# Four transformer layers with context attention, MLP blocks and residual updates

A Trainium2 kernel in raw Bass, and a series of changes to it. Each change is traced through the code, then its result is given.

The kernel keeps its rows in SBUF as eight tiles of 128 tokens and passes them through an attention and MLP block (L0), two attentions and an MLP (L1), a context attention and MLP (L2), and two attentions and an MLP (L3). Each engine has its own instruction list: sync loads weights, with per-head weights going through the three-slot `ring`, and the tensor engine writes all products and transposes into the eight banks of `ps`. The scalar engine copies results out with bias, `Exp` or Gelu, the vector engine computes statistics, maxima and the residual rows, and Pool computes `rstd`, scales probabilities and adds bias rows. Most buffers have two slots chosen by the parity of tile, head or block. Only semaphores with running counts order the engines, such as `rows_done` for finished residual updates and `head_used` for finished heads.

## The inputs

The reference program's inputs, by name, type and shape:

~~~text
x: float32 [4, 256, 256]
ctx_2048: float32 [4, 64, 256]
mask_BxS2_ik0: int32 [4, 64]
mask_BxS2_bf1: bool [4, 64]
L0_xattn_q_w: float32 [256, 256]
L0_xattn_q_b: float32 [256]
L0_xattn_kv_w: float32 [256, 512]
L0_xattn_kv_b: float32 [512]
L0_xattn_out_w: float32 [256, 256]
L0_xattn_out_b: float32 [256]
L0_xattn_postnorm_w: float32 [256]
L0_xattn_mlp_w1: float32 [256, 1024]
L0_xattn_mlp_b1: float32 [1024]
L0_xattn_mlp_w2: float32 [1024, 256]
L0_xattn_mlp_b2: float32 [256]
L1_xattn_ln1_scale: float32 [256]
L1_xattn_ln1_offset: float32 [256]
L1_xattn_wq1: float32 [256, 2048]
L1_xattn_bq1: float32 [2048]
L1_xattn_wk1: float32 [256, 2048]
L1_xattn_bk1: float32 [2048]
L1_xattn_wv1: float32 [256, 2048]
L1_xattn_bv1: float32 [2048]
L1_xattn_wo1: float32 [2048, 256]
L1_xattn_bo1: float32 [256]
L1_xattn_bias_k1: float32 [1, 1, 16, 128]
L1_xattn_bias_v1: float32 [1, 1, 16, 128]
L1_xattn_ln2_scale: float32 [256]
L1_xattn_ln2_offset: float32 [256]
L1_xattn_wq2: float32 [256, 2048]
L1_xattn_bq2: float32 [2048]
L1_xattn_wk2: float32 [256, 2048]
L1_xattn_bk2: float32 [2048]
L1_xattn_wv2: float32 [256, 2048]
L1_xattn_bv2: float32 [2048]
L1_xattn_wo2: float32 [2048, 256]
L1_xattn_bo2: float32 [256]
L1_xattn_bias_k2: float32 [1, 1, 16, 128]
L1_xattn_bias_v2: float32 [1, 1, 16, 128]
L1_xattn_ln_mlp_scale: float32 [256]
L1_xattn_ln_mlp_offset: float32 [256]
L1_xattn_w_fc1: float32 [256, 1024]
L1_xattn_b_fc1: float32 [1024]
L1_xattn_w_fc2: float32 [1024, 256]
L1_xattn_b_fc2: float32 [256]
L2_xattn_ln1_w: float32 [256]
L2_xattn_ln1_b: float32 [256]
L2_xattn_q_w: float32 [256, 256]
L2_xattn_q_b: float32 [256]
L2_xattn_k_w: float32 [256, 256]
L2_xattn_k_b: float32 [256]
L2_xattn_v_w: float32 [256, 256]
L2_xattn_v_b: float32 [256]
L2_xattn_cproj_w: float32 [256, 256]
L2_xattn_cproj_b: float32 [256]
L2_xattn_ln2_w: float32 [256]
L2_xattn_ln2_b: float32 [256]
L2_xattn_fc_w: float32 [256, 1024]
L2_xattn_fc_b: float32 [1024]
L2_xattn_proj_w: float32 [1024, 256]
L2_xattn_proj_b: float32 [256]
L3_xattn_ln1_scale: float32 [256]
L3_xattn_ln1_offset: float32 [256]
L3_xattn_wq1: float32 [256, 2048]
L3_xattn_bq1: float32 [2048]
L3_xattn_wk1: float32 [256, 2048]
L3_xattn_bk1: float32 [2048]
L3_xattn_wv1: float32 [256, 2048]
L3_xattn_bv1: float32 [2048]
L3_xattn_wo1: float32 [2048, 256]
L3_xattn_bo1: float32 [256]
L3_xattn_bias_k1: float32 [1, 1, 16, 128]
L3_xattn_bias_v1: float32 [1, 1, 16, 128]
L3_xattn_ln2_scale: float32 [256]
L3_xattn_ln2_offset: float32 [256]
L3_xattn_wq2: float32 [256, 2048]
L3_xattn_bq2: float32 [2048]
L3_xattn_wk2: float32 [256, 2048]
L3_xattn_bk2: float32 [2048]
L3_xattn_wv2: float32 [256, 2048]
L3_xattn_bv2: float32 [2048]
L3_xattn_wo2: float32 [2048, 256]
L3_xattn_bo2: float32 [256]
L3_xattn_bias_k2: float32 [1, 1, 16, 128]
L3_xattn_bias_v2: float32 [1, 1, 16, 128]
L3_xattn_ln_mlp_scale: float32 [256]
L3_xattn_ln_mlp_offset: float32 [256]
L3_xattn_w_fc1: float32 [256, 1024]
L3_xattn_b_fc1: float32 [1024]
L3_xattn_w_fc2: float32 [1024, 256]
L3_xattn_b_fc2: float32 [256]
~~~

## The kernel

This version passes the check below. Parts that the changes do not touch are left out, as marked.

~~~python
import numpy as np
from contextlib import ExitStack
import concourse.bass as bass
from concourse import mybir
F32 = mybir.dt.float32
F32R = mybir.dt.float32r
I32 = mybir.dt.int32
U8 = mybir.dt.uint8
ACT = mybir.ActivationFunctionType
ALU = mybir.AluOpType
AX = mybir.AxisListType
P = 128
D = 256
DH = D // P
B = 4
S = 256
C = 64
TOK = B * S
TILES = TOK // P
H = 16
PAIRS = H // 2
HD = 16
HK = 128
F = 1024
FT = F // P
KEYS0 = S + C
VO = HD + 1
MASKED = -1.0e30
WIDTH = 4 * D
RING = 3
ATTN = [("L1", 1), ("L1", 2), ("L3", 1), ("L3", 2)]
COLS = {}
def _col(name, n):
    COLS[name] = (sum(w for _, w in COLS.values()), n)
# ... lines 35 to 60 left out
NCOLS = sum(w for _, w in COLS.values())
ROWS = ["L0_out_b", "L0_mlp_b2", "L1_b_fc2", "L2_cproj_b", "L2_proj_b", "L3_b_fc2"]
UPDATES = [("L0", TILES), ("M0", B), ("T0", TILES), ("T1", TILES), ("M1", B),
           ("L2", TILES), ("M2", B), ("T2", TILES), ("T3", TILES), ("M3", B)]
def rows_before(phase):
    n = 0
    for name, k in UPDATES:
        if name == phase:
            return n
        n += k
    return n
# ... lines 72 to 78 left out
def build(nc, t):
    ctx = ExitStack()
    with ctx:
        def sb(name, shape, dt=F32):
            return ctx.enter_context(nc.sbuf_tensor(name, shape, dt))
        def sem(name):
            return ctx.enter_context(nc.semaphore(name))
# ... lines 86 to 100 left out
        A = arena[:, 0:8192].rearrange("p (d g r s k) -> p d g r s k", d=DH, g=2, r=PAIRS, s=4)
        VW = arena[:, 8192:16384].rearrange("p (b r n) -> p b r n", b=B, r=PAIRS)
# ... lines 103 to 112 left out
        HL = sb("HL", [P, DH, 2, KEYS0 + S], F32R)
        copies = sb("copies", [P, 2, 2, P], F32R)
        KQ = sb("KQ", [P, 3, 2, KEYS0], F32R)
        kq_full = sb("kq_full", [P, 2, KEYS0])
        KC = arena[:, 5632:9728].rearrange("p (m b n) -> p m b n", m=4, b=B)
        VC = sb("VC", [P, B, PAIRS, 2, VO])
# ... lines 119 to 122 left out
        cb_round = sb("cb_round", [2, B * C + 1], F32R)
        VWb = sb("VWb", [VO, 2, D])
        bvz = sb("bvz", [P, H, VO])
        bo = sb("bo", [1, 4, D])
        ring = sb("ring", [P, RING, WIDTH])
        wp2 = ring[:, 0:2, :]
        vw2 = ring[:, 2, :].rearrange("p (w d n) -> p w d n", w=2, d=DH)
        w1 = sb("w1", [P, DH, F])
        w2 = sb("w2", [P, FT, D])
        KT = sb("KT", [P, 2, B * C + 1])
        VT = sb("VT", [P, 2, B * C])
        z = sb("z", [P, 2, 2, D])
        hT = sb("hT", [P, 2, DH, 2 * P])
        stat = sb("stat", [P, 2, 2, 6])
        mv = sb("mv", [P, 2, 2, 2])
        var = sb("var", [P, 2, 2])
        rstd = sb("rstd", [P, 2, 2])
        neg_half = sb("neg_half", [P, 2])
        sq = sb("sq", [P, D])
        PN = H * C + H + 1
# ... lines 143 to 153 left out
        ps = ctx.enter_context(nc.psum_tensor("ps", [P, 8, 512], F32))
# ... lines 155 to 183 left out
        o0_ready = sem("o0_ready")
        rinv0_ready = sem("rinv0_ready")
        w0_pool = sem("w0_pool")
        t0_ps = sem("t0_ps")
        pt0_ready = sem("pt0_ready")
        kv_ps = sem("kv_ps")
        k_ready = sem("k_ready")
        kb_ready = sem("kb_ready")
        v_ready = sem("v_ready")
        a_ps = sem("a_ps")
        a_ready = sem("a_ready")
        vw_ps = sem("vw_ps")
        vw_act = sem("vw_act")
        vw_dve = sem("vw_dve")
        head_used = sem("head_used")
        vwb_ps = sem("vwb_ps")
        vwb_ready = sem("vwb_ready")
        z_ready = sem("z_ready")
        zT_ps = sem("zT_ps")
# ... lines 203 to 232 left out
        dve_step = sem("dve_step")
        def col(name, i=0, n=1):
            at = COLS[name][0] + i
            return cols[:, at:at + n]
        HALF = H // 2 * C
# ... lines 238 to 248 left out
        JOBS = jobs()
        NJ = len(JOBS)
        NJ0 = NJ - 8
        def job_bank(n):
            return 4 + n if n < 3 else 7 if n < NJ0 else (n - NJ0) % 7
        def act_jobs(n):
            return (n + 1) // 2
        BASE_BANK = (7, 7, 4, 5)
        OUT0 = 2 * PAIRS + 4
        block = ctx.enter_context(nc.Block())
        MLPS = {"M0": ("L0", 0), "M1": ("L1", 1), "M2": ("L2", 2), "M3": ("L3", 3)}
        @block.sync
        def _(sp):
# ... lines 262 to 275 left out
            def load_mlp(l):
                if l > 0:
                    sp.wait_ge(rows_done, rows_before(f"M{l - 1}") + B)
                sp.dma_start(w1[:, :, :], t["w1"][l]).then_inc(in_mlp, 16)
                sp.dma_start(w2[:, :, :], t["w2"][l]).then_inc(in_mlp, 16)
            def load_keys(a):
                if a > 0:
                    sp.wait_ge(vwb_ps, 2 * a - 1)
                sp.dma_start(bvz[:, :, :], t["bvz"][a]).then_inc(in_bv, 16)
                for h in range(H):
                    n = a * H + h
                    if n >= RING:
                        sp.wait_ge(head_used, n - RING + 1)
                    sp.dma_start(ring[:, n % RING, :], t["heads"][a, h]).then_inc(in_ring[n % RING], 16)
            load_mlp(0)
            load_keys(0)
            load_mlp(1)
            load_keys(1)
            sp.wait_ge(head_used, 2 * H)
            sp.dma_start(wp2, t["wp2"]).then_inc(in_l2, 16)
            sp.dma_start(vw2, t["vw2"]).then_inc(in_l2, 16)
# ... lines 297 to 306 left out
        def _(pool):
# ... lines 308 to 317 left out
            g.memset(prob[:, :, PN - 1:PN], 1.0).then_inc(pool_set, 1)
            pool.wait_ge(pool_set, 10)
            g.affine_select(out=ident[:, :], in_=ident[:, :], compare_op=ALU.not_equal, fill=1.0,
                            base=0, pattern=[[-1, P]], channel_multiplier=1).then_inc(pool_set, 1)
# ... lines 322 to 326 left out
            g.affine_select(out=perm[:, H:VO], in_=perm[:, H:VO], compare_op=ALU.not_equal, fill=1.0,
                            base=-H, pattern=[[-1, 1]], channel_multiplier=1).then_inc(pool_set, 1)
            g.memset(e16[:, HD:VO], 1.0).then_inc(pool_set, 1)
            g.memset(e16q[:, :].rearrange("p (q r) -> p q r", q=4)[:, :, HD:HD + 1], 1.0).then_inc(pool_set, 1)
            g.memset(e48[:, :].rearrange("p (q r) -> p q r", q=2)[:, :, 48:49], 1.0).then_inc(pool_set, 1)
            pool.wait_ge(pool_set, 17)
            g.memset(VC[0:C, :, :, 0, HD:VO], 1.0).then_inc(pool_set, 1)
            pool.wait_ge(pool_set, 18)
            g.memset(VC[C:P, :, :, 1, HD:VO], 1.0).then_inc(pool_set, 1)
            pool.wait_ge(pool_set, 19)
            g.memset(neg_half[:, :], -0.5).then_inc(consts_ready, 1)
            pool.wait_ge(consts_ready, 1)
            def add_row(dst, n, name):
                g.tensor_tensor(dst[:, n, :], x[:, n, :], brow[:, ROWS.index(name), :], ALU.add).then_inc(xb_ready, 1)
            pool.wait_ge(in_vec, 80)
            def keys(a, heads):
                for h in heads:
                    n = a * H + h
                    if n >= 2:
                        pool.wait_ge(a_ps, n - 1)
                    else:
                        pool.wait_ge(in_vec, 80)
                    l, i = ATTN[a]
                    g.tensor_copy(KT[:, n % 2, B * C:B * C + 1], col(f"{l}_bias_k{i}", h)).then_inc(kb_ready, 1)
            pool.wait_ge(in_w0, 16 * 4)
            for n in range(TILES * PAIRS):
                pool.wait_ge(rinv0_ready, n + 1)
                w = prob0[:, n % 3, :].rearrange("p (e c) -> p e c", e=2)
                g.tensor_tensor(w, w, rinv[:, n % 2, 0:2].unsqueeze(2).broadcast_to([P, 2, KEYS0]), ALU.mult)\
                    .then_inc(w0_pool, 1)
                if n < TILES:
                    add_row(x0, n, "L0_out_b")
            def power(phase, i, width):
                n, k = norms_before(phase) + i, i % 2
                pool.wait_ge(var_ready, n + 1)
                g.tensor_tensor(rstd[:, k, 0:width], var[:, k, 0:width], neg_half[:, 0:width], ALU.pow)\
                    .then_inc(rstd_ready, 1)
            def first_norms(a):
                power(f"T{a}", 0, 1)
                power(f"T{a}", 1, 1)
            def tokens(a):
                for n in range(TILES):
                    k = n % 2
                    if n + 2 < TILES:
                        power(f"T{a}", n + 2, 1)
                    pool.wait_ge(rinv_ready, 8 * a + n + 1)
                    pm = prob[:, k, 0:H // 2 * C].rearrange("p (h c) -> p h c", c=C)
                    g.tensor_tensor(pm, pm, rinv[:, k, 0:H // 2].unsqueeze(2).broadcast_to([P, H // 2, C]), ALU.mult)
                    pb = prob[:, k, H * C:H * C + H]
                    g.tensor_tensor(pb, pb, rinv[:, k, :], ALU.mult).then_inc(p_ready, 1)
            def mlp_rows(l, name):
                power(f"M{l}", 0, 2)
                power(f"M{l}", 1, 2)
                for b in range(B):
                    if 1 <= b < B - 1:
                        power(f"M{l}", b + 1, 2)
                    for n in (2 * b, 2 * b + 1):
                        if l > 0:
                            pool.wait_ge(zm_ready, l * B + b + 1)
                        add_row(x, n, name)
                    if l == 1 and b == 0:
                        pool.wait_ge(rows_done, rows_before("M1"))
                        g.memset(arena[:, 5632:9728], 0.0).then_inc(kc_clear, 1)
            pool.wait_ge(xb_ready, TILES)
            mlp_rows(0, "L0_mlp_b2")
            keys(0, range(2))
# ... lines 393 to 402 left out
            for n in range(TILES):
                if n + 2 < TILES:
                    power("L2", n + 2, 1)
                pool.wait_ge(z_ready, 2 * TILES + n + 1)
                add_row(x, n, "L2_cproj_b")
            mlp_rows(2, "L2_proj_b")
# ... lines 409 to 418 left out
        def _(pe):
            mm = nc.tensor.matmul
            def project(lo, hi):
                for n in range(lo, hi):
# ... lines 423 to 426 left out
                    if kind == "kc":
                        for d in range(DH):
                            mm(o[:, 0:B * C], wp2[:, d, 512 + i * P:512 + (i + 1) * P], ctxT[:, 0, d, :],
                               start=(d == 0), stop=False)
                        mm(o[:, 0:B * C], e16q[:, :], mask[0:1, l, :], start=False, stop=True).then_inc(proj_ps, 1)
                    elif kind == "vc":
                        w = vw0 if l == 0 else vw2[:, 0, :, :]
# ... lines 434 to 441 left out
            def attend0():
                N = TILES * PAIRS
                def pair_of(n):
                    return n // 2, n // 2 // PAIRS, (n // 2) % PAIRS, n % 2
# ... lines 446 to 467 left out
                def scores(n):
# ... lines 469 to 482 left out
                    last.then_inc(s0_ps, 1)
                def turn(n):
                    pe.wait_ge(w0_pool, n + 1)
                    if n == 0:
                        pe.wait_ge(base_copied, 4)
                    if n >= 1:
                        pe.wait_ge(pt0_ready, n)
                    for c in range(5):
                        last = nc.tensor.transpose(ps[:, 4 + c // 4, (c % 4) * P:(c % 4 + 1) * P],
                                                   prob0[:, n % 3, c * P:(c + 1) * P], ident[:, :])
                    last.then_inc(t0_ps, 1)
# ... lines 494 to 574 left out
                    pe.wait_ge(rows_done, g)
                    output(g)
            def heads_kv(a, h):
                n = a * H + h
                k, w = n % 2, ring[:, n % RING, :]
                pe.wait_ge(in_ring[n % RING], 16 * (n // RING + 1))
                if h >= 2:
                    pe.wait_ge(k_ready, n - 1)
                    pe.wait_ge(v_ready, n - 1)
                for d in range(DH):
                    mm(ps[:, k, 0:B * C], w[:, d * P:(d + 1) * P], ctxT[:, 0, d, :], start=(d == 0), stop=(d == 1))
                for d in range(DH):
                    last = mm(ps[:, k, 256:512], w[:, 256 + d * P:256 + (d + 1) * P], ctxT[:, h % 2, d, :],
                              start=(d == 0), stop=(d == 1))
                last.then_inc(kv_ps, 1)
            def turn_z(tile, n, bank=7):
                k = tile % 2
                pe.wait_ge(z_ready, n + 1)
                if n >= 1:
# ... lines 594 to 597 left out
            def keys(a, seq):
                l, i = ATTN[a]
                def products(h):
                    n = a * H + h
                    k, w = n % 2, ring[:, n % RING, :]
                    pe.wait_ge(k_ready, n + 1)
                    pe.wait_ge(kb_ready, n + 1)
                    if n >= 1:
                        pe.wait_ge(a_ready, n)
                    for d in range(DH):
                        mm(ps[:, 2 + d, 0:B * C + 1], w[:, 512 + d * P:512 + (d + 1) * P], KT[:, k, :], start=True, stop=True)
                    mm(ps[0:2, 4, 0:B * C + 1], col(f"{l}_bq{i}", 2 * h, 2), KT[:, k, :], start=True, stop=True).then_inc(a_ps, 1)
                    pe.wait_ge(v_ready, n + 1)
                    if h == 0:
                        pe.wait_ge(rows_done, rows_before(f"T{a}"))
                    if n >= 2:
                        pe.wait_ge(vw_act, n - 1)
                        pe.wait_ge(vw_dve, n - 1)
                    for g in range(2):
                        last = mm(ps[:, 5 + k, g * D:(g + 1) * D], VT[:, k, g * P:(g + 1) * P], w[:, 768:1024],
                                  start=True, stop=True)
                    last.then_inc(vw_ps, 1)
                    if h == 0:
                        pe.wait_ge(in_bv, 16 * (a + 1))
                    mm(ps[0:VO, 7, 0:D], bvz[:, h, :], w[:, 768:1024], start=(h == 0), stop=False).then_inc(head_used, 1)
                for h in range(H):
                    if h >= 1 and h + 1 < H:
                        heads_kv(a, h + 1)
                    if h == 1:
                        pe.wait_ge(h_ready, seq * TILES + 1)
                    products(h)
                    if h == 0:
                        turn_z(0, seq * TILES, bank=6)
                mm(ps[0:VO, 7, 0:D], e16[:, :], bo[:, a, :], start=False, stop=True).then_inc(vwb_ps, 1)
            def tokens(a, seq):
                base = seq * TILES
                pe.wait_ge(a_ready, H * (a + 1))
                pe.wait_ge(ones_ready, 1)
                def odd_bias_rows():
                    pe.wait_ge(vwb_ready, 2 * a + 1)
                    pe.wait_ge(vw_act, H * (a + 1))
                    pe.wait_ge(vw_dve, H * (a + 1))
                    mm(ps[0:VO, 6, 0:D], perm[:, :], VWb[:, 0, :], start=True, stop=True).then_inc(vwb_ps, 1)
                def scores(g):
                    n, k, b = base + g, g % 2, g // 2
# ... lines 643 to 659 left out
                    for d in range(DH):
                        mm(ps[:, 2, 0:H], hT[:, k, d, 0:P], Ab[:, d, b % 2, :], start=(d == 0), stop=False)
                    mm(ps[:, 2, 0:H], ones_r[:, :], cbb[:, b % 2, :], start=False, stop=True).then_inc(s_ps, 1)
                def turn_p(g):
                    n, k = base + g, g % 2
# ... lines 665 to 670 left out
                    for c in range(PAIRS):
                        nc.tensor.transpose(ps[:, 3 + c // 4, (c % 4) * P:(c % 4 + 1) * P],
                                            prob[:, k, c * P:(c + 1) * P], ident[:, :])
                    nc.tensor.transpose(ps[0:VO, 5, 0:P], prob[:, k, H * C:PN], ident[:, :]).then_inc(pT_ps, 1)
                def output(g):
                    n, k, b = base + g, g % 2, g // 2
# ... lines 677 to 682 left out
                    for c in range(PAIRS):
                        mm(ps[:, 6, 0:D], pT[:, k, c, :], VW[:, b, c, :], start=(c == 0), stop=False)
                    mm(ps[:, 6, 0:D], pT[0:VO, k, 8, :], VWb[:, b % 2, :], start=False, stop=True).then_inc(o_ps, 1)
                for i in range(TILES + 1):
                    if i < TILES:
# ... lines 688 to 700 left out
            def attend2(seq):
# ... lines 702 to 738 left out
                def output(g):
                    pe.wait_ge(oT_ready, g + 1)
                    for d in range(DH):
                        last = mm(ps[:, 3, 256:512], oT[:, g % 2, d, :], vw2[:, 1, d, :], start=(d == 0), stop=(d == 1))
                    last.then_inc(o_ps, 1)
                def turns(gz, go):
                    if 1 <= gz <= TILES:
                        pe.wait_ge(h_ready, base + gz)
                    if 1 <= go <= TILES:
                        pe.wait_ge(oT_ready, go)
                    if 0 <= go < TILES:
                        pe.wait_ge(on_ready, go + 1)
                        for d in range(DH):
                            last = nc.tensor.transpose(ps[:, 7, 256 + d * P:256 + (d + 1) * P],
                                                       on[:, go % 2, d * P:(d + 1) * P], ident[:, :])
                        last.then_inc(oT_ps, 1)
                    if gz < TILES:
                        pe.wait_ge(z_ready, base + gz + 1)
                        for d in range(DH):
# ... lines 758 to 782 left out
            def mlp(l):
                base = l * B
                pe.wait_ge(in_mlp, 32 * (l + 1))
                def turn(b):
                    k = b % 2
                    pe.wait_ge(zm_ready, base + b + 1)
                    if b >= 1:
                        pe.wait_ge(hm_ready, base + b)
                    for d in range(DH):
                        for u in range(2):
                            last = nc.tensor.transpose(ps[:, 4, d * 256 + u * P:d * 256 + (u + 1) * P],
                                                       z[:, k, u, d * P:(d + 1) * P], ident[:, :])
                    last.then_inc(zmT_ps, 1)
                def up(b):
                    k = b % 2
                    pe.wait_ge(hm_ready, base + b + 1)
                    for f in range(FT):
                        if b >= 1 and f % 2 == 0:
                            pe.wait_ge(hid_ready, (base + b - 1) * FT + f + 2)
                        for d in range(DH):
                            last = mm(ps[:, f // 2, (f % 2) * 256:(f % 2 + 1) * 256], w1[:, d, f * P:(f + 1) * P],
                                      hT[:, k, d, :], start=(d == 0), stop=(d == 1))
                        last.then_inc(f1_ps, 1)
                        if f == FT // 2 - 1 and b + 1 < B:
                            turn(b + 1)
                def down(b):
                    k = b % 2
                    pe.wait_ge(hid_ready, (base + b + 1) * FT)
                    if b >= 1:
                        pe.wait_ge(rows_done, rows_before(f"M{l}") + b)
                    for u in range(2):
                        for f in range(FT):
                            last = mm(ps[:, 5 + u, 0:D], hid[:, k, f, u * P:(u + 1) * P], w2[:, f, :],
                                      start=(f == 0), stop=(f == FT - 1))
                    last.then_inc(f2_ps, 1)
                turn(0)
                pe.wait_ge(rows_done, rows_before(f"M{l}"))
                for i in range(B + 1):
                    if i < B:
                        up(i)
                    elif l % 2 == 0:
                        pe.wait_ge(hid_ready, (base + B - 1) * FT + 4)
                        heads_kv(l, 0)
                        heads_kv(l, 1)
                    if i >= 1:
                        down(i - 1)
            pe.wait_ge(in_base, 32)
            attend0()
            mlp(0)
            keys(0, 0)
            tokens(0, 0)
            keys(1, 1)
            tokens(1, 1)
            mlp(1)
# ... lines 837 to 843 left out
        def job_out(eng, copy, n):
            kind, l, i, j = JOBS[n]
            o = ps[:, job_bank(n), :]
            if kind == "kc":
                c = COLS["L2_k_b"][0] + i
                for j in range(4):
                    at = slice(32 * j, 32 * j + 32)
                    last = copy(KC[at, i, :, j * C:(j + 1) * C], o[at, 0:B * C].rearrange("p (b n) -> p b n", b=B),
                                cols[at, c:c + 1])
                return last
            if kind == "v0":
                ov = o[:, 0:D].rearrange("p (r e c) -> p r e c", r=PAIRS, e=2)
                copy(V0[:, i, :, 0:HD], ov[:, :, 0, :], None)
                return copy(V0[:, i, :, 3 * HD:4 * HD], ov[:, :, 1, :], None)
            ov = o[:, 0:D].rearrange("p (r e c) -> p r e c", r=PAIRS, e=2)
            if l == 0:
                copy(VC0[0:C, i, :, 0:HD], ov[0:C, :, 0, :], None)
                return copy(VC0[C:P, i, :, HD:2 * HD], ov[C:P, :, 1, :], None)
            copy(VC[0:C, i, :, 0, 0:HD], ov[0:C, :, 0, :], None)
            return copy(VC[C:P, i, :, 1, 0:HD], ov[C:P, :, 1, :], None)
        @block.scalar
        def _(act):
            a_ = nc.scalar.activation
            def copy(out, in_, bias):
                if bias is None:
                    return a_(out, in_, ACT.Copy)
                return a_(out, in_, ACT.Identity, bias=bias)
            act.wait_ge(in_vec, 80)
            def base0(t):
# ... lines 873 to 878 left out
                a_(kq_full[:, t % 2, 0:width], ps[:, bank, 0:width], ACT.Identity,
                   bias=col("L0_q_b" if w else "L0_k_b", m)).then_inc(base_copied, 1)
            def spread0(n):
                pair, w = n // 2, n % 2
# ... lines 883 to 886 left out
                a_(KQ[:, pair % 3, w, 0:width], ps[:, 7, 0:width], ACT.Identity,
                   bias=col("row48") if w else col("zero")).then_inc(kq_ready, 1)
            def exp0(n):
                act.wait_ge(nb_ready, n + 1)
# ... lines 891 to 899 left out
            def values0(pair):
# ... lines 901 to 906 left out
                a_(oT0[at, b % 2, :, m, :], ps[at, 6, 0:2 * P].rearrange("p (u n) -> p u n", u=2), ACT.Identity,
                   bias=cols[at, c:c + 1]).then_inc(o0_ready, 1)
            def turned_o(n, bias, at):
                k = n % 2
                act.wait_ge(oT_ps, n + 1)
                for d in range(DH):
                    last = a_(oT[:, k, d, :], ps[:, 7, at + d * P:at + (d + 1) * P], ACT.Identity, bias=col(bias, d))
                last.then_inc(oT_ready, 1)
            N = TILES * PAIRS
            def job0(n):
                act.wait_ge(proj_ps, n + 1)
                job_out(act, copy, n).then_inc(proj_act, 1)
# ... lines 919 to 940 left out
            def scaled(n, scale, offset, bank=7):
                k = n % 2
                act.wait_ge(zT_ps, n + 1)
                for d in range(DH):
                    last = a_(hT[:, k, d, 0:P], ps[:, bank, d * P:(d + 1) * P], ACT.Identity,
                              scale=col(scale, d), bias=col(offset, d))
                last.then_inc(h_ready, 1)
            def mlp(l, scale, offset, bias, gelu):
                base = l * B
                def turned(b):
                    k = b % 2
                    act.wait_ge(zmT_ps, base + b + 1)
                    for d in range(DH):
                        last = a_(hT[:, k, d, :], ps[:, 4, d * 256:(d + 1) * 256], ACT.Identity,
                                  scale=col(scale, d), bias=col(offset, d))
                    last.then_inc(hm_ready, 1)
                turned(0)
                for b in range(B):
                    if b >= 2:
                        act.wait_ge(f2_ps, base + b - 1)
                    for f in range(FT):
                        if f % 2 == 0:
                            act.wait_ge(f1_ps, (base + b) * FT + f + 2)
                        a_(hid[:, b % 2, f, :], ps[:, f // 2, (f % 2) * 256:(f % 2 + 1) * 256], gelu,
                           bias=col(bias, f)).then_inc(hid_ready, 1)
                        if f == FT // 2 - 1 and b + 1 < B:
                            turned(b + 1)
            def keys(a, seq):
                l, i = ATTN[a]
                for step in range(H + 1):
                    n = a * H + step
                    k = n % 2
                    if step < H:
                        act.wait_ge(kv_ps, n + 1)
                        if n >= 2:
                            act.wait_ge(a_ps, n - 1)
                        a_(KT[:, k, 0:B * C], ps[:, k, 0:B * C], ACT.Identity, bias=col(f"{l}_bk{i}", step))\
                            .then_inc(k_ready, 1)
                        if n >= 2:
                            act.wait_ge(vw_ps, n - 1)
                        a_(VT[:, k, :], ps[:, k, 256:512], ACT.Identity, bias=col(f"{l}_bv{i}", step))\
                            .then_inc(v_ready, 1)
                    if step >= 1:
                        n, h = n - 1, step - 1
                        act.wait_ge(vw_ps, n + 1)
                        a_(VW[C:P, 1 - h % 2:B:2, h // 2, :], ps[C:P, 5 + n % 2, :].rearrange("p (g n) -> p g n", g=2),
                           ACT.Copy).then_inc(vw_act, 1)
                    if step == 1:
                        scaled(seq * TILES, f"{l}_ln{i}_scale", f"{l}_ln{i}_offset", bank=6)
            def tokens(a, seq):
                base = seq * TILES
                l, i = ATTN[a]
                for g in range(TILES + 1):
                    if g >= 1:
                        n, k = base + g - 1, (g - 1) % 2
                        act.wait_ge(pT_ps, n + 1)
                        a_(pT[:, k, 0:4, :], ps[:, 3, :].rearrange("p (c n) -> p c n", c=4), ACT.Copy).then_inc(pT_act, 1)
                    if g + 1 < TILES:
                        scaled(base + g + 1, f"{l}_ln{i}_scale", f"{l}_ln{i}_offset")
                    if g < TILES:
                        n, k = base + g, g % 2
                        act.wait_ge(sub_half, 8 * a + g + 1)
                        a_(prob[:, k, 0:HALF], prob[:, k, 0:HALF], ACT.Exp, scale=float(HK) ** -0.5).then_inc(e_half, 1)
                        act.wait_ge(s_used, n + 1)
                        a_(prob[:, k, HALF:H * C + H], prob[:, k, HALF:H * C + H], ACT.Exp, scale=float(HK) ** -0.5)\
                            .then_inc(e_ready, 1)
            def attend2(seq):
                base = seq * TILES
                act.wait_ge(kc_clear, 1)
                for n in range(NJ0, NJ, 2):
                    act.wait_ge(proj_ps, n + 1)
                    job_out(act, copy, n).then_inc(proj_act, 1)
                scaled(base, "L2_ln1_w", "L2_ln1_b")
                scaled(base + 1, "L2_ln1_w", "L2_ln1_b")
                for i in range(TILES + 2):
                    if 1 <= i <= TILES:
                        n, k = base + i - 1, (i - 1) % 2
                        act.wait_ge(pT_ps, n + 1)
                        for half in range(2):
                            last = a_(pT[:, k, 4 * half:4 * half + 4, :],
                                      ps[:, 5 + half, :].rearrange("p (c n) -> p c n", c=4), ACT.Copy)
                        last.then_inc(pT_act, 1)
                    if i < TILES:
                        n, k = base + i, i % 2
                        act.wait_ge(s_used, n + 1)
                        a_(prob[:, k, 0:H * C], prob[:, k, 0:H * C], ACT.Exp, scale=float(HD) ** -0.5)\
                            .then_inc(e_ready, 1)
                    if i >= 2:
                        if i + 2 < TILES:
                            act.wait_ge(zT_ps, base + i + 3)
                        turned_o(i - 2, "L2_v_b", 256)
                    if i + 2 < TILES:
                        scaled(base + i + 2, "L2_ln1_w", "L2_ln1_b")
            mlp(0, "L0_postnorm_w", "zero", "L0_mlp_b1", ACT.Gelu_apprx_tanh)
            keys(0, 0)
            tokens(0, 0)
            keys(1, 1)
            tokens(1, 1)
            mlp(1, "L1_ln_mlp_scale", "L1_ln_mlp_offset", "L1_b_fc1", ACT.Gelu)
            attend2(2)
# ... lines 1041 to 1047 left out
        def _(dve):
            v = nc.vector
            steps = [0]
            def link(ins):
                steps[0] += 1
                ins.then_inc(dve_step, 1)
                dve.wait_ge(dve_step, steps[0])
            def copy(out, in_, bias):
                if bias is None:
                    return v.tensor_copy(out, in_)
                return v.tensor_scalar(out, in_, bias, None, ALU.add)
# ... lines 1059 to 1064 left out
            def split0(t):
# ... lines 1066 to 1071 left out
                full = kq_full[:, t % 2, 0:width]
                v.tensor_copy(HL[:, m, 0, at], full).then_inc(hl_step, 1)
                dve.wait_ge(hl_step, t + 1)
                v.tensor_tensor(HL[:, m, 1, at], full, HL[:, m, 0, at].bitcast(F32), ALU.subtract).then_inc(hl_ready, 1)
            def job0(n):
                dve.wait_ge(proj_ps, n + 1)
                job_out(dve, copy, n).then_inc(proj_dve, 1)
# ... lines 1079 to 1102 left out
            def rows0(g):
                dve.wait_ge(o_ps, g + 1)
                dve.wait_ge(xb_ready, g + 1)
                v.tensor_tensor(x0[:, g, :], ps[:, 7, 256:512], x0[:, g, :], ALU.add).then_inc(rows_done, 1)
            N = TILES * PAIRS
            for i in range(N + 4):
# ... lines 1109 to 1130 left out
            def normalise(dst, src, k, u, rms):
                if rms:
                    return v.tensor_scalar(dst, src, rstd[:, k, u:u + 1], None, ALU.mult)
                return v.tensor_scalar(dst, src, mv[:, k, u, 0:1], rstd[:, k, u:u + 1], ALU.subtract, ALU.mult)
            def mlp_spread(l, b):
                src, rms = (x0, True) if l == 0 else (x, False)
                for u in range(2):
                    last = spread(src[:, 2 * b + u, :], b % 2, u, rms)
                last.then_inc(var_ready, 1)
# ... lines 1140 to 1148 left out
            def mlp(l):
                base = l * B
                dve.wait_ge(rows_done, rows_before(f"M{l}"))
                mlp_spread(l, 1)
                mlp_z(l, 1)
                for b in range(B):
                    if b + 2 < B:
                        mlp_spread(l, b + 2)
                        mlp_z(l, b + 2)
                    if l == 1 and b == B - 1:
                        dve.wait_ge(zmT_ps, base + B)
                        dve.wait_ge(rows_done, rows_before("M1") + B // 2 + 1)
                        first_z2()
                    dve.wait_ge(f2_ps, base + b + 1)
                    dve.wait_ge(xb_ready, TILES * XB_AT[f"M{l}"] + 2 * b + 2)
                    v.tensor_tensor(x[:, 2 * b:2 * b + 2, :], ps[:, 5:7, 0:D], x[:, 2 * b:2 * b + 2, :], ALU.add)\
                        .then_inc(rows_done, 1)
            def first_z2():
                tile_spread(0)
                tile_spread(1)
                for g in range(2):
                    tile_z("L2", 2 * TILES + g, g)
                    tile_spread(g + 2)
            CBP = COLS["cb_parts"][0]
            def keys(a, seq):
                dve.wait_ge(rows_done, rows_before(f"T{a}"))
                tile_spread(0)
                tile_spread(1)
                tile_z(f"T{a}", seq * TILES, 0)
                for h in range(H):
                    n = a * H + h
                    k, par = n % 2, h % 2
                    dve.wait_ge(a_ps, n + 1)
                    slots = slice(0, 4, 3) if par == 0 else slice(1, 3)
                    for d in range(DH):
                        v.tensor_copy(A[:, d, :, h // 2, slots, :],
                                      ps[:, 2 + d, 0:B * C].rearrange("p (g s k) -> p g s k", g=2, s=2))
                    link(v.tensor_scalar(cb_round[:, :], ps[0:2, 4, 0:B * C + 1], cols[0:2, CBP + 1:CBP + 2], None,
                                         ALU.mult))
                    def parts(dst, lo, hi, fold):
                        return v.scalar_tensor_tensor(dst, fold(ps[0:2, 4, lo:hi]), cols[0:2, CBP:CBP + 1],
                                                      fold(cb_round[:, lo:hi].bitcast(F32)), ALU.mult, ALU.add)
                    for g in range(2):
                        parts(cb[:, g, h // 2, slots, :], 2 * g * C, 2 * (g + 1) * C,
                              lambda ap: ap.rearrange("p (s k) -> p s k", s=2))
                    for e in range(2):
                        at = h ^ e
                        v.tensor_copy(Ab[:, :, e, at:at + 1], ps[:, 2:4, B * C:B * C + 1])
                        last = parts(cbb[:, e, at:at + 1], B * C, B * C + 1, lambda ap: ap)
                    last.then_inc(a_ready, 1)
                    dve.wait_ge(vw_ps, n + 1)
                    v.tensor_copy(VW[0:C, par:B:2, h // 2, :], ps[0:C, 5 + k, :].rearrange("p (g n) -> p g n", g=2))\
                        .then_inc(vw_dve, 1)
                dve.wait_ge(vwb_ps, 2 * a + 1)
                v.tensor_copy(VWb[:, 0, :], ps[0:VO, 7, 0:D]).then_inc(vwb_ready, 1)
            def tile_spread(g):
                spread(x[:, g, :], g % 2, 0, False).then_inc(var_ready, 1)
            def tile_z(phase, n, g):
                k = g % 2
                if n >= 2:
                    dve.wait_ge(zT_ps, n - 1)
                dve.wait_ge(rstd_ready, norms_before(phase) + g + 1)
                normalise(z[:, k, 0, :], x[:, g, :], k, 0, False).then_inc(z_ready, 1)
            def tokens(a, seq):
                base = seq * TILES
                for g in range(TILES + 1):
# ... lines 1215 to 1226 left out
                    if g >= 1:
                        dve.wait_ge(pT_ps, n)
                        v.tensor_copy(pT[:, 1 - k, 4:8, :], ps[:, 4, :].rearrange("p (c n) -> p c n", c=4))
                        v.tensor_copy(pT[0:VO, 1 - k, 8, :], ps[0:VO, 5, 0:P]).then_inc(pT_dve, 1)
                    if g == TILES and a % 2 == 1:
                        mlp_z(a, 0)
                    if g < TILES:
# ... lines 1234 to 1236 left out
                        def of(stats, half):
                            return stats[:, k, half * H // 2:(half + 1) * H // 2].unsqueeze(2)\
                                .broadcast_to([P, H // 2, C])
                        dve.wait_ge(s_ps, n + 1)
                        link(v.tensor_reduce(mx[:, k, H // 2:H], main[1], AX.X, ALU.max))
                        link(v.tensor_tensor(mx2[:, k, :], mx[:, k, :], ps[:, 2, 0:H], ALU.max))
                        v.tensor_tensor(pm[0], main[0], of(mx2, 0), ALU.subtract).then_inc(sub_half, 1)
                        v.tensor_tensor(pm[1], main[1], of(mx2, 1), ALU.subtract)
                        v.tensor_tensor(pb, ps[:, 2, 0:H], mx2[:, k, :], ALU.subtract).then_inc(s_used, 1)
                        if g == 0:
                            dve.wait_ge(vwb_ps, 2 * a + 2)
                            v.tensor_copy(VWb[:, 1, :], ps[0:VO, 6, 0:D]).then_inc(vwb_ready, 1)
                        dve.wait_ge(e_half, 8 * a + g + 1)
                        v.tensor_reduce(sm[:, k, 0:H // 2], pm[0], AX.X, ALU.add)
# ... lines 1251 to 1256 left out
                    if g >= 1:
                        dve.wait_ge(o_ps, TILES + base + g)
                        v.tensor_tensor(x[:, g - 1, :], ps[:, 6, 0:D], x[:, g - 1, :], ALU.add).then_inc(rows_done, 1)
            def attend2(seq):
                base = seq * TILES
                dve.wait_ge(rows_done, rows_before("L2"))
                dve.wait_ge(kc_clear, 1)
                for n in range(NJ0 + 1, NJ, 2):
                    dve.wait_ge(proj_ps, n + 1)
                    job_out(dve, copy, n).then_inc(proj_dve, 1)
                def queries(g):
                    dve.wait_ge(q_ps, g + 1)
                    v.tensor_tensor(qT2[:, g % 2, :, :], ps[:, 4, :].rearrange("p (m n) -> p m n", m=4),
                                    col("L2_q_b", 0, 4).unsqueeze(2).broadcast_to([P, 4, P]), ALU.add)\
                        .then_inc(q_ready, 1)
                def values(g):
                    k = g % 2
                    dve.wait_ge(pv_ps, g + 1)
                    o = ps[:, 0:2, 256:256 + PAIRS * VO].rearrange("p q (h c) -> p q h c", h=PAIRS)
                    rk = rinv[:, k, :].rearrange("p (q h) -> p q h", q=2)
                    link(v.reciprocal(rk, o[:, :, :, HD]))
                    v.tensor_tensor(on[:, k, :].rearrange("p (q h c) -> p q h c", q=2, h=PAIRS), o[:, :, :, 0:HD],
                                    rk.unsqueeze(3).broadcast_to([P, 2, PAIRS, HD]), ALU.mult).then_inc(on_ready, 1)
                tile_z("L2", base + 2, 2)
                queries(0)
                for i in range(TILES + 3):
                    if i < TILES:
                        dve.wait_ge(s_ps, base + i + 1)
                    if 2 <= i < TILES + 2:
                        values(i - 2)
                    if i < TILES:
                        k = i % 2
                        main = ps[:, 0:4, 0:4 * C].rearrange("p m (j c) -> p m j c", c=C)
                        mj = mx[:, k, :].rearrange("p (m j) -> p m j", m=4)
                        pm = prob[:, k, 0:H * C].rearrange("p (m j c) -> p m j c", m=4, j=4)
                        link(v.tensor_reduce(mj, main, AX.X, ALU.max))
                        v.tensor_tensor(pm, main, mj.unsqueeze(3).broadcast_to([P, 4, 4, C]), ALU.subtract)\
                            .then_inc(s_used, 1)
                    if i == TILES:
                        dve.wait_ge(rows_done, rows_before("L2") + 2)
                        mlp_spread(2, 0)
                    if i == TILES + 1:
                        mlp_z(2, 0)
                    if i >= 3:
                        g = i - 3
                        dve.wait_ge(o_ps, TILES + base + g + 1)
                        dve.wait_ge(xb_ready, TILES * XB_AT["L2"] + g + 1)
                        v.tensor_tensor(x[:, g, :], ps[:, 3, 256:512], x[:, g, :], ALU.add).then_inc(rows_done, 1)
                    if i + 1 < TILES:
                        queries(i + 1)
                    if i + 4 < TILES:
                        tile_spread(i + 4)
                    if i + 3 < TILES:
                        tile_z("L2", base + i + 3, i + 3)
            XB_AT = {"M0": 1, "M1": 2, "L2": 3, "M2": 4, "M3": 5}
# ... lines 1312 to 1329 left out
def _halves(w):
    return np.ascontiguousarray(np.asarray(w).reshape(-1, P, w.shape[-1]).transpose(1, 0, 2))
def _padded(w):
    out = np.zeros((w.shape[0], H, 32), w.dtype)
    out[:, :, :HD] = w.reshape(w.shape[0], H, HD)
    return out.reshape(w.shape[0], H * 32)
# ... lines 1336 to 1343 left out
def _padded_bias(v, row16):
    out = np.zeros((H, 32), v.dtype)
    out[:, :HD] = v.reshape(H, HD)
    out[:, HD] = row16
    return out.reshape(4, P).T
# ... lines 1349 to 1414 left out
def kernel(**inputs):
# ... lines 1416 to 1419 left out
    for name, a in _layout(inputs).items():
        a = np.ascontiguousarray(a)
        arrays[f"in_{name}_dram"] = a
        t[name] = nc.dram_tensor(f"in_{name}_dram", a.shape, mybir.dt.from_np(a.dtype), kind="ExternalInput").ap()
    t["mask_i"] = t["mask_i"].broadcast_to([P, B * C])
    t["brow"] = t["brow"].unsqueeze(0).broadcast_to([P, len(ROWS), D])
    out = nc.dram_tensor("out_0_dram", (B, S, D), F32, kind="ExternalOutput").ap()
# ... lines 1427 to 1431 left out
~~~

## The check

Each version is built for the chip and then run in the instruction-level simulator with its race detector on. The run must end, and the outputs must be finite and agree with the reference within bounds. A version can fail by a data race (a PSUM bank conflict among them), a semaphore race, a deadlock, NaN or inf, wrong values, a read of memory that it has not written, or a refusal by the build. The simulator fills memory that was never written with NaN and refuses most reads of bytes that still belong to an earlier tile.

## Change 1, to the kernel above

~~~diff
--- before.py
+++ after.py
@@ -963,8 +963,8 @@
                             act.wait_ge(f1_ps, (base + b) * FT + f + 2)
                         a_(hid[:, b % 2, f, :], ps[:, f // 2, (f % 2) * 256:(f % 2 + 1) * 256], gelu,
                            bias=col(bias, f)).then_inc(hid_ready, 1)
-                        if f == FT // 2 - 1 and b + 1 < B:
-                            turned(b + 1)
+                    if b + 1 < B:
+                        turned(b + 1)
             def keys(a, seq):
                 l, i = ATTN[a]
                 for step in range(H + 1):
@@ -1006,7 +1006,6 @@
                             .then_inc(e_ready, 1)
             def attend2(seq):
                 base = seq * TILES
-                act.wait_ge(kc_clear, 1)
                 for n in range(NJ0, NJ, 2):
                     act.wait_ge(proj_ps, n + 1)
                     job_out(act, copy, n).then_inc(proj_act, 1)
~~~

In the scalar engine's `mlp`, `turned(b + 1)` moves from the middle of the `f` loop to after it, and the scalar engine's `attend2` no longer waits on `kc_clear`. Two things are to be checked: whether every wait in the tensor engine's `up` and `turn` can still be met with `hm_ready` raised later, and whether Pool's memset of `KC` stays ordered before the scalar engine's `job_out` writes.

`up(b)` opens with `pe.wait_ge(hm_ready, base + b + 1)`, and `turn(b + 1)` inside it asks for the same count. `hm_ready` `base + b + 2` now follows block b's eight `hid` writes, which need `f1_ps` from `up(b)` and, from b = 2, `f2_ps` from `down(b - 2)`, issued before `up(b)`. The `hid_ready` waits of `up(b)`, and of `down(b - 1)` behind it, name block b - 1. So `up(b + 1)` gets its count.

In `mlp_rows` Pool's memset of `KC` precedes the adds of rows 4 and 5. The Trainium skill (GPSIMD Engine Reference) says a core starts an instruction when its share of the previous one is finished, so `xb_ready` 22 follows the whole memset. The vector engine's row b = 2 waits for 8 * 2 + 6 = 22 and raises `rows_done` to `rows_before("M1") + 3`, which `down(3)` needs.

Job `NJ0` uses bank 0, which `up(3)` fills and the scalar engine reads for the job only after its `mlp(1)`. The job is issued behind `down(3)` in the tensor engine's own list, where `attend2(2)` follows `mlp(1)`, and `act.wait_ge(proj_ps, n + 1)` puts `job_out` after the memset.

Verdict: it passes the check.

Result: the version passed the check.

## Change 2, to the kernel above

This one passes the check and is taken as given; a later change starts from it.

~~~diff
--- before.py
+++ after.py
@@ -130,7 +130,10 @@
         w1 = sb("w1", [P, DH, F])
         w2 = sb("w2", [P, FT, D])
         KT = sb("KT", [P, 2, B * C + 1])
-        VT = sb("VT", [P, 2, B * C])
+        split_a = HL[:, :, :, :].rearrange("p m c n -> p (m c n)")
+        VT = split_a[:, 0:4 * B * C].rearrange("p (k c n) -> p k c n", k=2, c=2)
+        wo = split_a[:, 4 * B * C:4 * B * C + 4 * D].rearrange("p (k c n) -> p k c n", k=2, c=2)
+        bvs = KQ[:, :, :, :].rearrange("p k w n -> p (k w n)")[:, 0:2 * H * VO].rearrange("p (c n) -> p c n", c=2)
         z = sb("z", [P, 2, 2, D])
         hT = sb("hT", [P, 2, DH, 2 * P])
         stat = sb("stat", [P, 2, 2, 6])
@@ -190,6 +193,11 @@
         k_ready = sem("k_ready")
         kb_ready = sem("kb_ready")
         v_ready = sem("v_ready")
+        v_rest = sem("v_rest")
+        wo_ready = sem("wo_ready")
+        wo_rest = sem("wo_rest")
+        bv_ready = sem("bv_ready")
+        bv_rest = sem("bv_rest")
         a_ps = sem("a_ps")
         a_ready = sem("a_ready")
         vw_ps = sem("vw_ps")
@@ -348,6 +356,13 @@
                         pool.wait_ge(in_vec, 80)
                     l, i = ATTN[a]
                     g.tensor_copy(KT[:, n % 2, B * C:B * C + 1], col(f"{l}_bias_k{i}", h)).then_inc(kb_ready, 1)
+                    if h == 0:
+                        pool.wait_ge(bv_ready, a + 1)
+                        g.tensor_tensor(bvs[:, 1, :], bvz[:, :, :].rearrange("p h c -> p (h c)"),
+                                        bvs[:, 0, :].bitcast(F32), ALU.subtract).then_inc(bv_rest, 1)
+                    pool.wait_ge(wo_ready, n + 1)
+                    g.tensor_tensor(wo[:, n % 2, 1, :], ring[:, n % RING, 768:1024], wo[:, n % 2, 0, :].bitcast(F32),
+                                    ALU.subtract).then_inc(wo_rest, 1)
             pool.wait_ge(in_w0, 16 * 4)
             for n in range(TILES * PAIRS):
                 pool.wait_ge(rinv0_ready, n + 1)
@@ -581,6 +596,7 @@
                 if h >= 2:
                     pe.wait_ge(k_ready, n - 1)
                     pe.wait_ge(v_ready, n - 1)
+                    pe.wait_ge(v_rest, n - 1)
                 for d in range(DH):
                     mm(ps[:, k, 0:B * C], w[:, d * P:(d + 1) * P], ctxT[:, 0, d, :], start=(d == 0), stop=(d == 1))
                 for d in range(DH):
@@ -607,19 +623,24 @@
                     for d in range(DH):
                         mm(ps[:, 2 + d, 0:B * C + 1], w[:, 512 + d * P:512 + (d + 1) * P], KT[:, k, :], start=True, stop=True)
                     mm(ps[0:2, 4, 0:B * C + 1], col(f"{l}_bq{i}", 2 * h, 2), KT[:, k, :], start=True, stop=True).then_inc(a_ps, 1)
-                    pe.wait_ge(v_ready, n + 1)
+                    pe.wait_ge(v_rest, n + 1)
+                    pe.wait_ge(wo_rest, n + 1)
                     if h == 0:
                         pe.wait_ge(rows_done, rows_before(f"T{a}"))
                     if n >= 2:
                         pe.wait_ge(vw_act, n - 1)
                         pe.wait_ge(vw_dve, n - 1)
                     for g in range(2):
-                        last = mm(ps[:, 5 + k, g * D:(g + 1) * D], VT[:, k, g * P:(g + 1) * P], w[:, 768:1024],
-                                  start=True, stop=True)
+                        for p, (c, e) in enumerate(((0, 0), (0, 1), (1, 0))):
+                            last = mm(ps[:, 5 + k, g * D:(g + 1) * D], VT[:, k, c, g * P:(g + 1) * P], wo[:, k, e, :],
+                                      start=(p == 0), stop=(p == 2))
                     last.then_inc(vw_ps, 1)
                     if h == 0:
-                        pe.wait_ge(in_bv, 16 * (a + 1))
-                    mm(ps[0:VO, 7, 0:D], bvz[:, h, :], w[:, 768:1024], start=(h == 0), stop=False).then_inc(head_used, 1)
+                        pe.wait_ge(bv_rest, a + 1)
+                    for p, (c, e) in enumerate(((0, 0), (0, 1), (1, 0))):
+                        last = mm(ps[0:VO, 7, 0:D], bvs[:, c, h * VO:(h + 1) * VO], wo[:, k, e, :],
+                                  start=(h == 0 and p == 0), stop=False)
+                    last.then_inc(head_used, 1)
                 for h in range(H):
                     if h >= 1 and h + 1 < H:
                         heads_kv(a, h + 1)
@@ -967,6 +988,10 @@
                             turned(b + 1)
             def keys(a, seq):
                 l, i = ATTN[a]
+                act.wait_ge(in_bv, 16 * (a + 1))
+                if a > 0:
+                    act.wait_ge(head_used, a * H)
+                a_(bvs[:, 0, :], bvz[:, :, :].rearrange("p h c -> p (h c)"), ACT.Copy).then_inc(bv_ready, 1)
                 for step in range(H + 1):
                     n = a * H + step
                     k = n % 2
@@ -978,8 +1003,11 @@
                             .then_inc(k_ready, 1)
                         if n >= 2:
                             act.wait_ge(vw_ps, n - 1)
-                        a_(VT[:, k, :], ps[:, k, 256:512], ACT.Identity, bias=col(f"{l}_bv{i}", step))\
+                        a_(VT[:, k, 0, :], ps[:, k, 256:512], ACT.Identity, bias=col(f"{l}_bv{i}", step))\
                             .then_inc(v_ready, 1)
+                        if n >= 2:
+                            act.wait_ge(head_used, n - 1)
+                        a_(wo[:, k, 0, :], ring[:, n % RING, 768:1024], ACT.Copy).then_inc(wo_ready, 1)
                     if step >= 1:
                         n, h = n - 1, step - 1
                         act.wait_ge(vw_ps, n + 1)
@@ -1174,10 +1202,19 @@
                 dve.wait_ge(rows_done, rows_before(f"T{a}"))
                 tile_spread(0)
                 tile_spread(1)
+                l, i = ATTN[a]
+                def values_rest(h):
+                    n = a * H + h
+                    dve.wait_ge(v_ready, n + 1)
+                    v.scalar_tensor_tensor(VT[:, n % 2, 1, :], ps[:, n % 2, 256:512], col(f"{l}_bv{i}", h),
+                                           VT[:, n % 2, 0, :].bitcast(F32), ALU.add, ALU.subtract).then_inc(v_rest, 1)
+                values_rest(0)
                 tile_z(f"T{a}", seq * TILES, 0)
                 for h in range(H):
                     n = a * H + h
                     k, par = n % 2, h % 2
+                    if h + 1 < H:
+                        values_rest(h + 1)
                     dve.wait_ge(a_ps, n + 1)
                     slots = slice(0, 4, 3) if par == 0 else slice(1, 3)
                     for d in range(DH):
~~~

## Change 3, on top of change 2

~~~diff
--- before.py
+++ after.py
@@ -596,7 +596,6 @@
                 if h >= 2:
                     pe.wait_ge(k_ready, n - 1)
                     pe.wait_ge(v_ready, n - 1)
-                    pe.wait_ge(v_rest, n - 1)
                 for d in range(DH):
                     mm(ps[:, k, 0:B * C], w[:, d * P:(d + 1) * P], ctxT[:, 0, d, :], start=(d == 0), stop=(d == 1))
                 for d in range(DH):
~~~

The tensor engine's `heads_kv` no longer waits on `v_rest` before it writes bank `k` of `ps` again. Two things are to be checked: whether an earlier tensor-engine wait already orders the `values_rest` read of `ps[:, k, 256:512]` before that write, and whether the calls for heads 0 and 1, which skip the `h >= 2` waits, find both banks fully read.

`keys` calls `heads_kv(a, h + 1)` in the trip of h, so the call for head n stands behind `products` of head n - 2. That `products` holds `pe.wait_ge(v_rest, n + 1)` with its own n, which is the count n - 1 for the later head. `values_rest` raises `v_rest` once per head, in order, when its read of `ps[:, n % 2, 256:512]` is done. The tensor engine has therefore passed `v_rest` n - 1, the very count of the deleted line, before it issues a matmul into that bank again.

Heads 0 and 1 never ran the deleted line, which was under `if h >= 2:`. For a = 0 and 2 they are issued in `mlp`, after `pe.wait_ge(hid_ready, (base + B - 1) * FT + 4)`: the four `hid` reads f = 0 to 3 of the last block, which are banks 0 and 1. For a = 1, heads 16 and 17 come after `keys(0, 0)` has returned, so behind `products(15)` and its wait for `v_rest` 16; a = 3 repeats this 32 heads later. That count covers the remainder reads of heads 14 and 15, the last that `values_rest` has made in the two banks, and the deletion touches no other read.

Verdict: it passes the check.

Result: the version passed the check.

## Change 4, to the kernel above

~~~diff
--- before.py
+++ after.py
@@ -803,8 +803,6 @@
                             last = mm(ps[:, f // 2, (f % 2) * 256:(f % 2 + 1) * 256], w1[:, d, f * P:(f + 1) * P],
                                       hT[:, k, d, :], start=(d == 0), stop=(d == 1))
                         last.then_inc(f1_ps, 1)
-                        if f == FT // 2 - 1 and b + 1 < B:
-                            turn(b + 1)
                 def down(b):
                     k = b % 2
                     pe.wait_ge(hid_ready, (base + b + 1) * FT)
@@ -824,6 +822,8 @@
                         pe.wait_ge(hid_ready, (base + B - 1) * FT + 4)
                         heads_kv(l, 0)
                         heads_kv(l, 1)
+                    if i + 1 < B:
+                        turn(i + 1)
                     if i >= 1:
                         down(i - 1)
             pe.wait_ge(in_base, 32)
~~~

The tensor engine's `mlp` now issues `turn(i + 1)` after the whole of `up(i)` and before `down(i - 1)`, instead of halfway through `up`. Two things are to be checked: whether `up(i)` can finish while the scalar engine waits on `zmT_ps` between its two halves of `hid`, and whether the `zm_ready` count that `turn(i + 1)` needs can be reached before `down(i - 1)` is issued.

`up(b)` waits for `hm_ready` `base + b + 1` and, from b = 1, for `hid_ready` up to (base + b) * 8, all of block b - 1. `turn(b)` was issued right after `up(b - 1)`, so the scalar engine gets `zmT_ps` for `turned(b)` halfway through block b - 1 and finds `f1_ps` for its last four `hid` writes. Nothing in `up(b)` asks for a `hid` of block b: its eight outputs fill four banks, two to a bank. The scalar engine may stand at `turned(b + 1)` after f = 3 while `up(b)` runs to its end, and `turn(b + 1)` comes next.

The vector engine calls `mlp_z(l, 1)` before its loop, `mlp_z(l, 2)` in trip 0 ahead of its `f2_ps` wait, and `mlp_z(l, 3)` in trip 1, behind `f2_ps` `base + 1`. So `turn(1)` and `turn(2)` need no `down`. `turn(3)`, at i = 2, needs `down(0)`, issued at i = 1, and `down(0)` needs only block 0's `hid`. Pool's `mlp_rows` waits on `var_ready`, `zm_ready` and `rows_done`, which the vector engine raises. For l = 1 the vector engine's last trip also waits for `zmT_ps` `base + B`, from `turn(3)`, which is issued before `down(1)`.

Verdict: it passes the check.

Result: the version passed the check.

## Change 5, on top of change 4

~~~diff
--- before.py
+++ after.py
@@ -745,7 +745,7 @@
                     if 1 <= gz <= TILES:
                         pe.wait_ge(h_ready, base + gz)
                     if 1 <= go <= TILES:
-                        pe.wait_ge(oT_ready, go)
+                        pe.wait_ge(oT_ready, TILES + go)
                     if 0 <= go < TILES:
                         pe.wait_ge(on_ready, go + 1)
                         for d in range(DH):
~~~

In `turns` of the tensor engine's `attend2`, the wait on `oT_ready` before the `on` transposes is raised from `go` to `TILES + go`. Two things are to be checked: whether `turned_o` has read `ps[:, 7, 256:512]` for the previous tile before the transposes overwrite it, and whether `oT_ready` can reach `TILES + go` when that wait is met.

The transposes of tile go write `ps[:, 7, 256:512]`, the half bank that `turned_o(go - 1)` reads before `last.then_inc(oT_ready, 1)` brings `oT_ready` to go. A wait for `TILES + go` asks for more than go, so it lets no transpose through before that read. The overwrite is ordered.

`turned_o` runs once for each i from 2 to 9, so `oT_ready` gains eight counts in the layer. With go = 1 the wait asks for 8 + 1 = 9, more than all of them together.

At that point the turn with go = 0 has raised `oT_ps` to 1, and `turned_o(0)` can raise `oT_ready` to 1. `turned_o(1)` needs `oT_ps` 2, and that increment, `last.then_inc(oT_ps, 1)`, stands behind the wait in the same call of `turns`. The tensor engine waits for `oT_ready` 9 with 1 reached; the scalar engine cannot add a second count until the tensor engine passes. `output(1)` needs `oT_ready` 2 and never runs, so the L2 rows from tile 1 on are not added and `mlp(2)` has no complete input.

Verdict: it deadlocks.

Result: the version deadlocked.

~~~text
DeadlockException: Deadlock detected!
simulate(): machine quiescent with 17 timeline(s) still parked — deadlock:
  core 0 I-142: parked on SemWait { wait: SyncWait { sync_type: semaphore, id: 164, ant_name: Some("rows_done"), wait_mode: sem_ge_imm, wait_value: Some(40), wait_reg: None }, receive_overhead_ns: 0 }
  core 0 I-4206: parked on SemWait { wait: SyncWait { sync_type: semaphore, id: 171, ant_name: Some("oT_ready"), wait_mode: sem_ge_imm, wait_value: Some(9), wait_reg: None }, receive_overhead_ns: 12 }
  core 0 I-613: parked on SemWait { wait: SyncWait { sync_type: semaphore, id: 148, ant_name: Some("z_ready"), wait_mode: sem_ge_imm, wait_value: Some(24), wait_reg: None }, receive_overhead_ns: 35 }
[cut]
~~~
